# A change to a kernel

A Trainium2 kernel in raw Bass. Each change is traced through the code before it is run; then its result is given, and at the end why.

## The inputs

The reference program's inputs, by name, type and shape:

~~~text
x: float32 [32, 32, 512]
itok_Bx16_0_63: int32 [32, 16]
itok_B_207_1644: int32 [32]
itok_B_0_15: int32 [32]
condB_scale: float32 [32]
itok_Bx4096x4096_0_255: int32 [32, 512, 512]
condB_wscale: float32 [32]
itok_Bx4096_0_255: int32 [32, 512]
condB_bscale: float32 [32]
itok_B_3_7: int32 [32]
_lenS: int32 [32]
L0_cond_Wq: float32 [4096, 512]
L0_cond_Wk: float32 [1024, 512]
L0_cond_Wv: float32 [1024, 512]
L0_cond_Wo: float32 [512, 4096]
L0_cond_q_norm_w: float32 [128]
L0_cond_k_norm_w: float32 [128]
L0_cond_k_cache: float32 [64, 32, 8, 128]
L0_cond_v_cache: float32 [64, 32, 8, 128]
L1_cond_weights: float32 [16, 32, 32]
L2_cond_weight: float32 [512, 512]
L2_cond_bias: float32 [512]
L3_cond_A: float32 [8, 512, 16]
L3_cond_B: float32 [8, 16, 512]
~~~

## The kernel

This version passes the check below. Parts that the changes do not touch are left out, as marked.

~~~python
import numpy as np
import concourse.bass as bass
# ... lines 3 to 8 stand in the diff
ACT = mybir.ActivationFunctionType
AX = mybir.AxisListType
B, S, HID = 32, 32, 512
D, HQ, HK = 128, 32, 8
REP = HQ // HK
# ... lines 14 to 16 left out
P = 128
KC = HID // P
BT = P // S
TILES = B // BT
GH = 2
GROUPS = HK // GH
QH = GH * REP
ROUNDS = GROUPS * TILES
PAIRS = BT * GH
HALF = PAIRS // 2
CH = L // P
PCOLS = (CH + 1) * P
QKV = (QH + 2 * GH) * D
NORMED = QH + GH
CONDS, NAD, RANK = 16, 8, 16
SCALE = 1.0 / float(np.sqrt(D))
EPS = 1e-6
MASKED = -1e30
TWO_PI = 2.0 * np.pi
PI_1 = 6.28125
# ... lines 37 to 44 stand in the diff
    key_pos = np.concatenate([np.arange(L), np.full(S, -2.0 ** 31)]).astype(np.float32)
    inv_freq = (1.0 / np.float32(10000.0) ** (np.arange(0, D, 2, dtype=np.float32) / np.float32(D))).astype(np.float32)
    lane = np.arange(P)
    cols = np.zeros((P, 8), np.float32)
    cols[:, 0] = lane % S
# ... lines 50 to 57 left out
def build(nc, t):
    ctx = ExitStack()
    with ctx:
        def sb(name, shape, dt=F32):
            return ctx.enter_context(nc.sbuf_tensor(name + "_sb", shape, dt))
        def sem(name):
            return ctx.enter_context(nc.semaphore(name))
# ... lines 65 to 80 stand in the diff
        v_new = sb("v_new", [P, BT, GH * D])
        qT = sb("qT", [P, GH, BT, REP * S])
        kT_new = sb("kT_new", [P, GH, P])
        kv = sb("kv", [P, BT, CH, 2 * GH * D])
# ... lines 85 to 87 left out
        probs = sb("probs", [P, 2, PCOLS])
        sums = sb("sums", [P, PAIRS])
# ... lines 90 to 136 stand in the diff
            sp.dma_start(cols[:], t["c_cols"]).then_inc(s["params_in"], 16)
            sp.dma_start(kT[:, 0, 0:B * CH].bitcast(I32), t["tbl_rep"]).then_inc(s["params_in"], 16)
            sp.dma_start(small[:, 0, :].bitcast(I32), t["len_rep"]).then_inc(s["params_in"], 16)
            sp.dma_start(small[:, 1, 0:TILES].bitcast(I32), t["pos_rep"]).then_inc(s["params_in"], 16)
            sp.dma_start(cond_i[:], t["cond_rep"]).then_inc(s["params_in"], 16)
# ... lines 142 to 199 stand in the diff
                    sp.sem_inc(s["sync_waits"], 1)
                    sp.dma_start(t["out"][bass.ds(w * WAVE + j, 1)].rearrange("a p n -> (a p) n"), y[:, j, :]).then_inc(s["out_dma"], 16)
            sp.wait_ge(s["out_dma"], 16 * TILES)
        @block.gpsimd
        def _(po):
            po.memset(probs[:], 0.0).then_inc(s["zeroed"], 1)
# ... lines 206 to 208 left out
            def inverse_root(m1):
                po.wait_ge(s["ssq_done"], m1)
                po.sem_inc(s["pool_waits"], 1)
                po.tensor_scalar(varr[:], ssq[:], 1.0 / D, EPS, ALU.mult, ALU.add).then_inc(s["var_done"], 1)
                po.wait_ge(s["var_done"], m1)
                po.sem_inc(s["pool_waits"], 1)
# ... lines 215 to 221 stand in the diff
                                   ).then_inc(s[f"rows_now_in{b}"], 1)
                    po.wait_ge(s[f"rows_now_in{b}"], n)
                    po.sem_inc(s["pool_waits"], 1)
# ... lines 225 to 229 left out
            for i in range(TILES):
                po.indirect_dma_start(out=mix_all[:, i, :], out_offset=None, in_=t["mix"],
                                      in_offset=bass.IndirectOffsetOnAxis(ap=mix_rows[:, i:i + 1], axis=0)
                                      ).then_inc(s["mix_in"], 16)
            inverse_root(1)
            inverse_root(2)
            with po.Fori(2, ROUNDS) as n:
                gather(n)
                inverse_root(n + 1)
# ... lines 239 to 244 stand in the diff
            nc.scalar.activation(sin_t, sin_t, ACT.Sin)
            nc.scalar.activation(cos_t, cos_t, ACT.Sin).then_inc(s["achain"], 1)
            def take_proj(m, first=False):
                act.wait_ge(s["proj_psum"], 3 * m + 1)
# ... lines 249 to 251 left out
            def take_kv(m, first=False):
                act.wait_ge(s["proj_psum"], 3 * m + 3)
                nc.scalar.copy(qraw[:, QH:NORMED, :].rearrange("p h d -> p (h d)"), bank(MA, GH * D)).then_inc(s["raw_a"], 1)
                if not first:
                    act.wait_ge(s["vnew_in"], m * (16 * BT))
                nc.scalar.copy(v_nat[:], psum[:, 512 * MA + GH * D:512 * (MA + 1)]).then_inc(s["v_sb"], 1)
            def squares(m):
                act.wait_ge(s["raw_v"], m + 1)
# ... lines 260 to 266 stand in the diff
                nc.scalar.copy(qT[:, 0].rearrange("p b (j s) -> p j b s", j=REP),
                               bank(MA).rearrange("p (j b s) -> p j b s", j=REP, b=BT)).then_inc(s["qt_sb_a"], 1)
                act.wait_ge(s["kn_psum"], n + 1)
                nc.scalar.copy(kT_new[:].rearrange("p h k -> p (h k)"), bank(MA, GH * P)).then_inc(s["kn_sb"], 1)
            def keys(n, i):
                act.wait_ge(s["kt_psum"], n * PAIRS + (i + 1))
# ... lines 273 to 282 stand in the diff
                    if i < PAIRS:
                        act.wait_ge(s["s_done"], n * PAIRS + (i + 1))
# ... lines 285 to 290 stand in the diff
                        take_kv(n + 1)
                    if i == 4 and not last:
                        squares(n + 1)
                    if i == 6:
                        take_outputs(n, 0)
                if not last:
                    take_queries(n + 1)
                    keys(n + 1, 0)
                take_outputs(n, 1)
# ... lines 300 to 316 stand in the diff
                for j in range(WAVE):
                    act.wait_ge(s["f_x3tp"], w * WAVE + (j + 1))
                    nc.scalar.copy(x3T[:, j].rearrange("p k n -> p (k n)"), bank(4 + j % 2)).then_inc(s["f_x3ts"], 1)
        @block.vector
        def _(v):
            link = [0]
            def chained(ins):
                link[0] += 1
                ins.then_inc(s["chain"], 1)
                v.wait_ge(s["chain"], link[0])
# ... lines 327 to 339 left out
            HD = D // 2
# ... lines 341 to 344 left out
            for quarter, dst in ((0.0, qrope[:, 0:4, :]), (0.25, qrope[:, 4:8, :])):
# ... lines 346 to 351 left out
                chained(nc.vector.scalar_tensor_tensor(r, turns, -PI_3, r, ALU.mult, ALU.add))
                if quarter:
                    chained(nc.vector.tensor_scalar(r, r, TWO_PI / 4, None, ALU.add))
                ins = nc.vector.tensor_scalar(r, r, PI_F, -PI_F, ALU.min, ALU.max)
# ... lines 356 to 395 stand in the diff
            def add_halves(m):
                v.wait_ge(s["roped"], m + 1)
                nc.vector.tensor_tensor(rope_a[:], rope_a[:], rope_b[:], ALU.add).then_inc(s["rope_add"], 1)
            def normalise(m):
# ... lines 400 to 402 left out
                nc.vector.tensor_tensor(qrope[:], rope_a[:], rstd[:].unsqueeze(2).to_broadcast([P, NORMED, D]),
                                        ALU.mult).then_inc(s["ab_done"], 1)
            def take_queries(n):
                v.wait_ge(s["qt_psum"], 2 * n + 2)
                nc.vector.tensor_copy(qT[:, 1].rearrange("p b (j s) -> p j b s", j=REP),
                                      bank(MB).rearrange("p (j b s) -> p j b s", j=REP, b=BT)).then_inc(s["qt_sb_v"], 1)
# ... lines 409 to 426 stand in the diff
                            v.wait_ge(s["mask_done"], n * BT + (i // GH + 1))
                        if i >= 2:
                            v.wait_ge(s["p_sb"], n * PAIRS + (i - 1))
                        else:
                            v.wait_ge(s["p_sb"], n * PAIRS)
                        v.wait_ge(s["s_psum"], n * PAIRS + (i + 1))
                        v.sem_inc(s["vector_waits"], 1)
                        nc.vector.tensor_tensor_reduce(out=sc[:, i % 2, :], in0=psum[:, 512 * SC:512 * SC + KEYS],
                                                       in1=mask[:, i // GH, :], scale=-SCALE, scalar=3e38,
                                                       op0=ALU.add, op1=ALU.min,
                                                       accum_out=bias[:, i % 2:i % 2 + 1]).then_inc(s["s_done"], 1)
                    if 1 <= i <= PAIRS:
# ... lines 439 to 441 left out
                        else:
                            v.wait_ge(s["pv_done"], n * PAIRS)
                        v.wait_ge(s["pt_psum"], n * PAIRS + (j + 1))
                        nc.vector.tensor_copy(pT[:, j % 2, :], psum[:, 512 * PT:512 * PT + PCOLS]).then_inc(s["pt_sb"], 1)
                    if not last and i >= 2 and i % GH == 0:
# ... lines 447 to 452 stand in the diff
                            v.wait_ge(s["dw_done"], n)
# ... lines 454 to 469 stand in the diff
                        prepare_tail()
# ... lines 471 to 476 stand in the diff
                v.wait_ge(s["rows_v"], 2 * n + (half + 1))
                v.wait_ge(s["pv_done"], n * PAIRS + HALF * (half + 1))
                nc.vector.tensor_tensor(o_nat[:], bank(O).rearrange("p (i d) -> p i d", i=HALF),
                                        inv[:, HALF * half:HALF * (half + 1)].unsqueeze(2).to_broadcast([P, HALF, D]),
                                        ALU.mult).then_inc(s["o_sb"], 1)
            prepared = [0]
            def prepare(ins):
                prepared[0] += 1
# ... lines 485 to 492 stand in the diff
                for b in range(BT):
                    r = slice(S * b, S * (b + 1))
                    prepare(nc.vector.tensor_tensor(mix[r, :, S * b:S * (b + 1)], mix_all[r],
                                                    ident[r, S * b:S * (b + 1)].unsqueeze(1).to_broadcast([S, TILES, S]), ALU.add))
# ... lines 497 to 515 stand in the diff
                v.wait_ge(s["f_x3s"], (w + 1) * WAVE)
                v.wait_ge(s["out_dma"], w * (16 * WAVE))
                for j in range(WAVE):
                    v.wait_ge(s["f_yp"], w * WAVE + (j + 1))
                    nc.vector.tensor_tensor(y[:, j, :], bank(7 - j % 2), x3[:, j, :], ALU.add).then_inc(s["f_out"], 1)
        @block.tensor
# ... lines 522 to 539 stand in the diff
                if h == 0:
                    pe.wait_ge(s[f"kv_in{b}"], (n + 1) * (16 * CH))
                pe.wait_ge(s["kt_sb"], n * PAIRS + i)
                for c in range(CH):
                    ins = nc.tensor.transpose(bank(KT)[:, P * c:P * (c + 1)], kv[:, b, c, D * h:D * (h + 1)], ident[:])
                ins.then_inc(s["kt_psum"], 1)
            def queries(n, first=False):
                pe.wait_ge(s["ab_done"], n + 1)
                pe.wait_ge(s["v_sb"], n + 1)
                for j in range(REP):
                    ins = nc.tensor.transpose(bank(MA)[:, P * j:P * (j + 1)], qrope[:, j, :], ident[:])
# ... lines 551 to 553 left out
                for j in range(REP):
                    ins = nc.tensor.transpose(bank(MB)[:, P * j:P * (j + 1)], qrope[:, REP + j, :], ident[:])
                ins.then_inc(s["qt_psum"], 1)
                pe.wait_ge(s["qt_sb_a"], n + 1)
                for h in range(GH):
                    ins = nc.tensor.transpose(bank(MA)[:, P * h:P * (h + 1)], qrope[:, QH + h, :], ident[:])
# ... lines 560 to 565 left out
            def round_(n, last, first=False):
                for i in range(PAIRS + 2):
# ... lines 568 to 579 left out
                    if 1 <= i <= PAIRS:
# ... lines 581 to 583 left out
                        for c in range(CH + 1):
                            ins = nc.tensor.transpose(psum[:, 512 * PT + P * c:512 * PT + P * (c + 1)],
                                                      probs[:, j % 2, P * c:P * (c + 1)], ident[:])
                        ins.then_inc(s["pt_psum"], 1)
                    if i >= 2:
# ... lines 589 to 595 left out
                        for c in range(CH + 1):
                            vals = kv[:, b, c, D * (GH + h):D * (GH + h + 1)] if c < CH else v_new[:, b, D * h:D * (h + 1)]
                            ins = mm(bank(O)[:, D * (j % HALF):D * (j % HALF + 1)], pT[:, j % 2, P * c:P * (c + 1)], vals,
# ... lines 599 to 610 left out
                if not last:
                    queries(n + 1)
                    keys(n + 1, 0)
# ... lines 614 to 622 stand in the diff
                if half and not last:
                    pe.wait_ge(s["qt_sb_v"], n + 2)
                elif half:
                    pe.wait_ge(s["ot_sb"], 2 * n + 1)
                for j in range(HALF):
                    ins = nc.tensor.transpose(bank(MB)[:, P * j:P * (j + 1)], o_nat[:, j, :], ident[:])
# ... lines 629 to 633 left out
            output_projection(ROUNDS - 1)
            pe.wait_ge(s["wdone"], 1)
            pe.wait_ge(s["pt_sb"], ROUNDS * PAIRS)
            pe.wait_ge(s["o_sb"], 2 * ROUNDS)
# ... lines 638 to 644 stand in the diff
                        ins = mm(bank(j % 2)[:, P * k:P * (k + 1)], x1_now[:, j, P * k:P * (k + 1)],
                                 mix[:, bass.ds(w * WAVE + j, 1), :].rearrange("p a n -> p (a n)"), start=True, stop=True)
                    ins.then_inc(s["f_x2p"], 1)
                pe.wait_ge(s["tail_p"], TAIL_STEPS)
                for j in range(WAVE):
# ... lines 650 to 652 left out
                    for k in range(KC):
                        ins = mm(bank(2 + j % 2), x2T[:, j, k, :], wT[:, k, :], start=(k == 0), stop=(k == KC - 1))
                    ins.then_inc(s["f_x3p"], 1)
                for j in range(WAVE):
# ... lines 657 to 659 left out
                    for k in range(KC):
                        ins = nc.tensor.transpose(bank(4 + j % 2)[:, P * k:P * (k + 1)], x3[:, j, P * k:P * (k + 1)], ident[:])
                    ins.then_inc(s["f_x3tp"], 1)
                for j in range(WAVE):
# ... lines 664 to 666 left out
                    for k in range(KC):
                        ins = mm(bank(6)[:, P * j:P * (j + 1)], bT[:, k, :], x3T[:, j, k, :], start=(k == 0), stop=(k == KC - 1))
# ... lines 669 to 674 left out
def kernel(x, itok_Bx16_0_63, itok_B_207_1644, itok_B_0_15, condB_scale, itok_Bx4096x4096_0_255, condB_wscale,
# ... lines 676 to 692 left out
    arrays = {
# ... lines 694 to 698 left out
        "scale_rep": rep(condB_scale),
        "wscale_rep": rep(condB_wscale),
# ... lines 701 to 707 stand in the diff
        "kv": np.concatenate([cache(L0_cond_k_cache), cache(L0_cond_v_cache)], axis=2).reshape(GROUPS * PAGES * PSIZE, -1),
        "mix": np.asarray(L1_cond_weights).reshape(CONDS * S, S),
        "weightT": np.asarray(L2_cond_weight).reshape(HID, KC, P).transpose(2, 1, 0),
        "bias_rep": rep(L2_cond_bias),
# ... lines 712 to 716 left out
        "B_all": np.asarray(L3_cond_B).reshape(NAD * RANK, KC, P).transpose(2, 1, 0),
        "aid_rep": rep(np.repeat(np.asarray(itok_B_3_7), S)),
    }
    arrays = {k: np.ascontiguousarray(a) for k, a in arrays.items()}
# ... lines 721 to 726 stand in the diff
~~~

## The check

Each version is built for the chip and then run in the instruction-level simulator with its race detector on. The run must end, and the outputs must be finite and agree with the reference within bounds. A version can fail by a data race, a semaphore race, a deadlock, NaN or inf, wrong values, a read of memory that it has not written, or a refusal by the build. The simulator fills memory that was never written with NaN and refuses most reads of bytes that still belong to an earlier tile.

## Change 1, to the kernel above

~~~diff
--- before.py
+++ after.py
@@ -3,6 +3,7 @@
 from concourse import mybir
 from contextlib import ExitStack
 F32 = mybir.dt.float32
+F32R = mybir.dt.float32r
 I32 = mybir.dt.int32
 BF16 = mybir.dt.bfloat16
 ALU = mybir.AluOpType
@@ -37,8 +38,11 @@
 PI_2 = float(np.float32(np.round((TWO_PI - PI_1) * 2.0 ** 22) / 2.0 ** 22))
 PI_3 = float(TWO_PI - PI_1 - PI_2)
 WAVE = 4
+W_STEPS = (5, 7, 9)
+WO_STEPS = (4, 7)
+WO_PARTS = 2
 WAVES = TILES // WAVE
-TAIL_STEPS = 3 + BT + 2 + KC
+TAIL_STEPS = 4 + BT + 2 + KC
 ROUNDER = 1.5 * 2.0 ** 23
 PI_F = 3.1415925
 def constants():
@@ -65,16 +69,19 @@
         ident = sb("ident", [P, P])
         key_pos = sb("key_pos", [P, KEYS])
         cols = sb("cols", [P, 8])
-        acc = sb("acc", [P, TILES, HID])
-        wqkv = sb("wqkv", [P, KC, QKV])
-        wo = sb("wo", [P, QH, HID])
-        xT = sb("xT", [P, KC, P])
+        acc = sb("acc", [P, HID])
+        w_hi = sb("w_hi", [P, KC, QKV], F32R)
+        w_lo = sb("w_lo", [P, KC, QKV], F32R)
+        wo_hi = sb("wo_hi", [P, QH, HID], F32R)
+        wo_lo = sb("wo_lo", [P, QH, HID], F32R)
+        x_in = sb("x_in", [P, KC, P])
+        x_hi = sb("x_hi", [P, KC, P], F32R)
+        x_lo = sb("x_lo", [P, KC, P], F32R)
         qraw = sb("qraw", [P, NORMED, D])
         rope_a = sb("rope_a", [P, NORMED, D])
         rope_b = sb("rope_b", [P, NORMED, D])
         qrope = sb("qrope", [P, NORMED, D])
         ssq = sb("ssq", [P, NORMED])
-        squared = sb("squared", [P, NORMED, D])
         rstd = sb("rstd", [P, NORMED])
         varr = sb("varr", [P, NORMED])
         v_nat = sb("v_nat", [P, GH * D])
@@ -90,47 +97,54 @@
         inv = sb("inv", [P, PAIRS])
         pT = sb("pT", [P, 2, PCOLS])
         o_nat = sb("o_nat", [P, HALF, D])
-        oT = sb("oT", [P, QH, BT, S])
+        oT_hi = sb("oT_hi", [P, QH, BT, S], F32R)
+        oT_lo = sb("oT_lo", [P, QH, BT, S], F32R)
         page_rows = sb("page_rows", [P, GROUPS, B * CH], I32)
         rows_now = sb("rows_now", [P, BT, CH], I32)
         lens = sb("lens", [P, B])
         mask = sb("mask", [P, BT, KEYS], BF16)
-        rope_c = sb("rope_c", [P, TILES, 2, D])
-        rope_s = sb("rope_s", [P, TILES, 2, D])
+        rope = sb("rope", [P, 4, D])
         wT = sb("wT", [P, KC, HID])
         wq_in = sb("wq_in", [P, KC * HID], I32)
         dscale = sb("dscale", [P, B])
         small = sb("small", [P, 8, B])
-        bias_row = sb("bias_row", [P, HID])
         psum = ctx.enter_context(nc.psum_tensor("psum", [P, 8 * 512], F32))
         def bank(b, n=512):
             return psum[:, 512 * b:512 * b + n]
         SC, PT, KT, O, MA, MB = 0, 2, 4, 5, 6, 7
         names = """consts_in params_in big_in rows_ready tabs_in xt_in w_in w1_in w2_in wo_in vnew_in wq_loaded
-            pool_waits vector_waits sync_waits kv_in0 kv_in1 kv_in2 kv_in3 kv_used0 kv_used1 kv_used2 kv_used3 zeroed rows_now_in0 rows_now_in1 rows_now_in2 rows_now_in3 mix_in rows_v angles
+            x_hi_done x_lo_done w_hi_done w_lo_done wo_hi_done wo_lo_done w_parts wo_parts ropes_made ropes_out rope_in stream_in acc_in acc_out x1_in ot_hi
+            pool_waits vector_waits sync_waits kv_in0 kv_in1 kv_in2 kv_in3 kv_used0 kv_used1 kv_used2 kv_used3 zeroed
+            rows_now_in0 rows_now_in1 rows_now_in2 rows_now_in3 mix_in rows_v angles
             kt_psum kt_sb s_psum s_done p_sb pt_psum pt_sb pv_done o_sb ot_psum ot_sb
             qt_psum qt_sb_a qt_sb_v kn_psum kn_sb proj_psum raw_a raw_v v_sb
             sq_done ssq_done rstd_done ab_done roped rope_add mask_done lens_now_in var_done
             wo_psum acc_done dw_now dw_done chain achain
-            bq_psum cond_in l1_in f_cp f_x2p f_x2s f_x3p f_x3s f_x3tp f_x3ts f_bxp f_bxs f_yp f_out out_dma bias_done wdone tail_p""".split()
+            bq_psum cond_in l1_in f_x2p f_x2s f_x3p f_x3s f_x3tp f_x3ts f_bxp f_bxs f_yp f_out out_dma bias_done wdone tail_p""".split()
         s = {n: sem(n) for n in names}
         bcol = sb("bcol", [P, 8])
         mix_all = sb("mix_all", [P, TILES, S])
         cond_i = sb("cond_i", [P, TILES], I32)
         mix_rows = sb("mix_rows", [P, TILES], I32)
-        aid_i = sb("aid_i", [P, B * S], I32)
-        x1_now, x2T, x3, x3T = (kv[:, j] for j in range(4))
+        stage = wq_in[:].bitcast(F32)
+        w_stage = stage.rearrange("p (k n) -> p k n", k=KC)
+        wo_stage = stage.rearrange("p (h n) -> p h n", h=QH // WO_PARTS)
+        w_stages = [w_stage, kv[:, 0], kv[:, 1]]
+        ropes = kv[:, BT // 2:BT].rearrange("p b c (f d) -> p (b c) f d", f=4)
+        x2T, x3, x3T, y = (kv[:, j] for j in range(4))
         x2T = x2T.rearrange("p t (k n) -> p t k n", k=KC)
         x3T = x3T.rearrange("p t (k n) -> p t k n", k=KC)
-        y = wo[:, 0:WAVE, :]
-        bx = wo[:, WAVE, :].rearrange("p (t n) -> p t n", t=WAVE)
-        mix = aid_i[:].bitcast(F32).rearrange("p (t n) -> p t n", t=TILES)
-        bT = wqkv[:, 0, 0:KC * P].rearrange("p (k r) -> p k r", k=KC)
-        aT = wqkv[:, 1, 0:HID]
-        adapter = wqkv[:, 2, 0:B * S]
-        bq_i = wqkv[0:B, 3, 0:HID].bitcast(I32)
-        bq_f = wqkv[0:B, 3, HID:2 * HID]
-        wb = wqkv[0:B, 3, 2 * HID:2 * HID + P]
+        bx = o_nat
+        x1_now = stage.rearrange("p (t n) -> p t n", t=WAVE)
+        bT = qraw[:, 0:4, :]
+        aT = qraw[:, 4:8, :].rearrange("p h d -> p (h d)")
+        adapter = rope_a[:, 0:8, :].rearrange("p h d -> p (h d)")
+        aid_i = rope_b[:, 0:8, :].rearrange("p h d -> p (h d)").bitcast(I32)
+        mix = rope_b[:, 0:8, :]
+        bias_row = qrope[:, 0:4, :].rearrange("p h d -> p (h d)")
+        bq_f = qrope[0:B, 4:8, :].rearrange("p h d -> p (h d)")
+        wb = qrope[0:B, 8, :]
+        bq_i = rope[0:B].rearrange("p f d -> p (f d)").bitcast(I32)
         block = ctx.enter_context(nc.Block())
         @block.sync
         def _(sp):
@@ -142,58 +156,114 @@
             sp.dma_start(rope_a[:, 0, 0:D // 2], t["c_inv_freq"]).then_inc(s["params_in"], 16)
             sp.dma_start(rope_a[:, 1, :], t["q_norm_rep"]).then_inc(s["params_in"], 16)
             sp.dma_start(rope_a[:, 2, :], t["k_norm_rep"]).then_inc(s["params_in"], 16)
-            sp.dma_start(xT[:], t["xT"][0]).then_inc(s["xt_in"], 16)
+            sp.dma_start(x_in[:], t["xT"][0]).then_inc(s["xt_in"], 16)
             for part in range(3):
                 cs = slice(512 * part, 512 * (part + 1))
-                sp.dma_start(wqkv[:, :, cs], t["wqkv"][0][:, :, cs]).then_inc(s[("w_in", "w1_in", "w2_in")[part]], 16)
+                sp.dma_start(w_stages[part], t["wqkv"][0][:, :, cs]).then_inc(s[("w_in", "w1_in", "w2_in")[part]], 16)
             sp.dma_start(ident[:], t["c_ident"]).then_inc(s["consts_in"], 16)
             sp.dma_start(key_pos[:], t["c_key_pos"]).then_inc(s["big_in"], 16)
             sp.dma_start(small[:, 2, :], t["scale_rep"]).then_inc(s["big_in"], 16)
             sp.dma_start(small[:, 3, :], t["wscale_rep"]).then_inc(s["big_in"], 16)
             sp.dma_start(small[:, 4, :].bitcast(I32), t["zp_rep"]).then_inc(s["big_in"], 16)
             sp.dma_start(wT[:], t["weightT"]).then_inc(s["big_in"], 16)
-            sp.dma_start(bias_row[:], t["bias_rep"]).then_inc(s["big_in"], 16)
-            sp.dma_start(acc[:], t["x_nat"]).then_inc(s["big_in"], 16)
-            sp.dma_start(wo[:], t["wo"][0]).then_inc(s["wo_in"], 16)
+            sp.dma_start(t["stream"], t["x_nat"]).then_inc(s["stream_in"], 16)
+            sp.wait_ge(s["ropes_made"], 1)
+            sp.dma_start(t["ropes"], ropes.rearrange("p t f d -> p (t f d)")).then_inc(s["ropes_out"], 16)
             sp.wait_ge(s["zeroed"], 2)
-            def load_round(m, i):
-                sp.wait_ge(s["proj_psum"], m * 3)
+            def load_round(m, i, store=True, load=True, new_group=None):
+                sp.wait_ge(s["x_lo_done"], m)
                 sp.sem_inc(s["sync_waits"], 1)
-                sp.dma_start(xT[:], t["xT"][bass.ds(i, 1)].rearrange("a p k n -> p (a k) n")).then_inc(s["xt_in"], 16)
-                deltas_and_values(m - 1)
-            def deltas_and_values(m):
-                sp.wait_ge(s["dw_done"], m)
+                sp.dma_start(x_in[:], t["xT"][bass.ds(i, 1)].rearrange("a p k n -> p (a k) n")).then_inc(s["xt_in"], 16)
+                if store:
+                    store_stream(m - 3, i + (TILES - 3))
+                if load:
+                    load_stream(m - 2, i + (TILES - 2))
+                if new_group is not None:
+                    load_weights(new_group)
+                load_deltas(m - 1)
+                sp.wait_ge(s["roped"], m)
                 sp.sem_inc(s["sync_waits"], 1)
+                sp.dma_start(rope[:].rearrange("p f d -> p (f d)"), t["ropes"][:, bass.ds(i * (4 * D), 4 * D)]).then_inc(s["rope_in"], 16)
+                load_values(m - 1)
+            def load_weights(g):
+                sp.wait_ge(s["dw_done"], g * TILES - 1)
+                sp.sem_inc(s["sync_waits"], 1)
+                for part in range(3):
+                    if part:
+                        sp.wait_ge(s["w_lo_done"], g * 3 + part)
+                        sp.sem_inc(s["sync_waits"], 1)
+                    sp.dma_start(w_stage, t["wqkv"][bass.ds(g, 1), :, :, 512 * part:512 * (part + 1)].rearrange("a p k n -> p (a k) n")
+                                 ).then_inc(s["w_parts"], 16)
+                sp.wait_ge(s["w_lo_done"], g * 3 + 3)
+                sp.sem_inc(s["sync_waits"], 1)
+            def load_output_weights(g):
+                sp.wait_ge(s["dw_done"], g * TILES + 1)
+                sp.sem_inc(s["sync_waits"], 1)
+                for part in range(WO_PARTS):
+                    if part:
+                        sp.wait_ge(s["wo_lo_done"], g * WO_PARTS + part)
+                        sp.sem_inc(s["sync_waits"], 1)
+                    hs = slice(QH // WO_PARTS * part, QH // WO_PARTS * (part + 1))
+                    sp.dma_start(wo_stage, t["wo"][bass.ds(g, 1), :, hs, :].rearrange("a p h n -> p (a h) n")).then_inc(s["wo_parts"], 16)
+                sp.wait_ge(s["wo_lo_done"], (g + 1) * WO_PARTS)
+                sp.sem_inc(s["sync_waits"], 1)
+            def store_stream(n, i):
+                sp.wait_ge(s["acc_done"], n + 1)
+                sp.sem_inc(s["sync_waits"], 1)
+                sp.dma_start(t["stream"][bass.ds(i % TILES, 1)].rearrange("a p n -> (a p) n"), acc[:]).then_inc(s["acc_out"], 16)
+            def load_stream(n, i, first=False):
+                if not first:
+                    sp.wait_ge(s["acc_out"], n * 16)
+                    sp.sem_inc(s["sync_waits"], 1)
+                sp.dma_start(acc[:], t["stream"][bass.ds(i % TILES, 1)].rearrange("a p n -> (a p) n")).then_inc(s["acc_in"], 16)
+            def load_deltas(m):
+                if not (isinstance(m, int) and m == 0):
+                    sp.wait_ge(s["dw_done"], m)
+                    sp.sem_inc(s["sync_waits"], 1)
+                else:
+                    sp.wait_ge(s["w_lo_done"], 1)
                 sp.dma_start(wq_in[:], t["wq"][bass.ds(m, 1)].rearrange("a p n -> (a p) n")).then_inc(s["wq_loaded"], 16)
+            def load_values(m):
                 sp.wait_ge(s["v_sb"], m + 1)
                 sp.sem_inc(s["sync_waits"], 1)
-                sp.wait_ge(s["pv_done"], m * PAIRS)
-                sp.sem_inc(s["sync_waits"], 1)
+                if not (isinstance(m, int) and m == 0):
+                    sp.wait_ge(s["pv_done"], m * PAIRS)
+                    sp.sem_inc(s["sync_waits"], 1)
                 for b in range(BT):
                     sp.dma_start(v_new[0:S, b, :], v_nat[S * b:S * (b + 1), :]).then_inc(s["vnew_in"], 16)
-            with sp.Fori(1, TILES) as i:
+            load_round(1, 1, store=False, load=False)
+            sp.wait_ge(s["stream_in"], 16)
+            load_stream(0, 0, True)
+            load_output_weights(0)
+            load_round(2, 2, store=False, load=False)
+            with sp.Fori(3, TILES) as i:
                 load_round(i, i)
             with sp.Fori(1, GROUPS) as g:
-                sp.wait_ge(s["proj_psum"], g * (3 * TILES))
-                sp.sem_inc(s["sync_waits"], 1)
-                sp.dma_start(wqkv[:], t["wqkv"][bass.ds(g, 1)].rearrange("a p k n -> p (a k) n")).then_inc(s["w_in"], 16)
-                sp.wait_ge(s["w_in"], g * 16 + 16)
-                sp.sem_inc(s["sync_waits"], 1)
-                load_round(g * TILES, 0)
+                load_round(g * TILES, 0, new_group=g)
                 load_round(g * TILES + 1, 1)
-                sp.wait_ge(s["wo_psum"], g * TILES)
-                sp.sem_inc(s["sync_waits"], 1)
-                sp.dma_start(wo[:], t["wo"][bass.ds(g, 1)].rearrange("a p h n -> p (a h) n")).then_inc(s["wo_in"], 16)
+                load_output_weights(g)
                 with sp.Fori(2, TILES) as i:
                     load_round(g * TILES + i, i)
-            deltas_and_values(ROUNDS - 1)
-            sp.wait_ge(s["proj_psum"], 3 * ROUNDS)
+            store_stream(ROUNDS - 3, ROUNDS - 3)
+            load_stream(ROUNDS - 2, ROUNDS - 2)
+            load_deltas(ROUNDS - 1)
+            load_values(ROUNDS - 1)
+            sp.wait_ge(s["kn_psum"], ROUNDS)
             sp.dma_start(bT, t["B_all"]).then_inc(s["tabs_in"], 16)
             sp.dma_start(aT, t["A_all"]).then_inc(s["tabs_in"], 16)
-            sp.dma_start(aid_i[:], t["aid_rep"]).then_inc(s["tabs_in"], 16)
+            sp.dma_start(aid_i, t["aid_rep"]).then_inc(s["tabs_in"], 16)
             sp.dma_start(bq_i, t["bq"]).then_inc(s["tabs_in"], 16)
             sp.dma_start(bcol[0:B, 0:1], t["scale_col"]).then_inc(s["tabs_in"], 16)
             sp.dma_start(bcol[0:B, 1:2], t["bscale_col"]).then_inc(s["tabs_in"], 16)
+            sp.dma_start(bias_row, t["bias_rep"]).then_inc(s["tabs_in"], 16)
+            sp.wait_ge(s["dw_done"], ROUNDS)
+            sp.dma_start(x1_now, t["stream"][0:WAVE].rearrange("t p n -> p t n")).then_inc(s["x1_in"], 16)
+            store_stream(ROUNDS - 2, ROUNDS - 2)
+            load_stream(ROUNDS - 1, ROUNDS - 1)
+            store_stream(ROUNDS - 1, ROUNDS - 1)
+            sp.wait_ge(s["acc_out"], 16 * ROUNDS)
+            sp.wait_ge(s["f_x2p"], WAVE)
+            sp.dma_start(x1_now, t["stream"][WAVE:2 * WAVE].rearrange("t p n -> p t n")).then_inc(s["x1_in"], 16)
             with sp.Fori(0, WAVES) as w:
                 for j in range(WAVE):
                     sp.wait_ge(s["f_out"], w * WAVE + (j + 1))
@@ -215,7 +285,13 @@
                 po.tensor_tensor(rstd[:], varr[:], cols[:, 2:3].to_broadcast([P, NORMED]), ALU.pow).then_inc(s["rstd_done"], 1)
             def gather(n, first=False):
                 for b in range(BT):
-                    if not first:
+                    if first:
+                        if b < 2:
+                            po.wait_ge(s["w_lo_done"], b + 2)
+                        elif b == 2:
+                            po.wait_ge(s["ropes_out"], 16)
+                            po.wait_ge(s["roped"], 1)
+                    else:
                         po.wait_ge(s[f"kv_used{b}"], n - 1)
                         po.sem_inc(s["pool_waits"], 1)
                     po.tensor_copy(rows_now[:, b, :], rows[:, bass.ds((n - 1) * (BT * CH) + b * CH, CH)]
@@ -239,6 +315,21 @@
             gather(ROUNDS)
         @block.scalar
         def _(act):
+            def split_tokens(m):
+                act.wait_ge(s["xt_in"], 16 * (m + 1))
+                if not (isinstance(m, int) and m == 0):
+                    act.wait_ge(s["proj_psum"], 3 * m)
+                nc.scalar.copy(x_hi[:], x_in[:]).then_inc(s["x_hi_done"], 1)
+            def split_weights(part, landed=w_stage):
+                cs = slice(512 * part, 512 * (part + 1))
+                nc.scalar.copy(w_hi[:, :, cs], landed).then_inc(s["w_hi_done"], 1)
+            def split_output_weights(part):
+                hs = slice(QH // WO_PARTS * part, QH // WO_PARTS * (part + 1))
+                nc.scalar.copy(wo_hi[:, hs, :], wo_stage).then_inc(s["wo_hi_done"], 1)
+            split_tokens(0)
+            for part, landed in enumerate(("w_in", "w1_in", "w2_in")):
+                act.wait_ge(s[landed], 16)
+                split_weights(part, w_stages[part])
             sin_t = qrope[:, 0:4, :].rearrange("p h d -> p (h d)")
             cos_t = qrope[:, 4:8, :].rearrange("p h d -> p (h d)")
             act.wait_ge(s["angles"], 1)
@@ -260,7 +351,7 @@
                 act.wait_ge(s["raw_a"], 2 * m + 2)
                 act.wait_ge(s["rstd_done"], m)
                 for h in range(NORMED):
-                    ins = nc.scalar.activation(squared[:, h, :], qraw[:, h, :], ACT.Square, accum_out=ssq[:, h:h + 1])
+                    ins = nc.scalar.activation(qrope[:, h, :], qraw[:, h, :], ACT.Square, accum_out=ssq[:, h:h + 1])
                 ins.then_inc(s["ssq_done"], 1)
             def take_queries(n):
                 act.wait_ge(s["qt_psum"], 2 * n + 1)
@@ -273,10 +364,11 @@
                 nc.scalar.copy(kT[:, i % 2, :], bank(KT)).then_inc(s["kt_sb"], 1)
             take_proj(0, True)
             take_kv(0, True)
+            act.wait_ge(s["ropes_made"], 1)
             squares(0)
             take_queries(0)
             keys(0, 0)
-            def round_(n, last):
+            def round_(n, last=False, new_group=None, new_outputs=None):
                 for i in range(PAIRS + 2):
                     if i + 1 < PAIRS:
                         keys(n, i + 1)
@@ -285,6 +377,16 @@
                         act.wait_ge(s["pt_psum"], n * PAIRS + (i - 1 if i >= 2 else 0))
                         nc.scalar.activation(probs[:, i % 2, 0:KEYS], sc[:, i % 2, :], ACT.Exp, bias=bias[:, i % 2:i % 2 + 1],
                                              scale=-1.0, accum_out=sums[:, i:i + 1]).then_inc(s["p_sb"], 1)
+                    if i == 0 and not last:
+                        split_tokens(n + 1)
+                    if new_group is not None and i in W_STEPS:
+                        part = W_STEPS.index(i)
+                        act.wait_ge(s["w_parts"], (new_group - 1) * 48 + 16 * (part + 1))
+                        split_weights(part)
+                    if new_outputs is not None and i in WO_STEPS:
+                        part = WO_STEPS.index(i)
+                        act.wait_ge(s["wo_parts"], new_outputs * (16 * WO_PARTS) + 16 * (part + 1))
+                        split_output_weights(part)
                     if i == 1 and not last:
                         take_proj(n + 1)
                     if i == 3 and not last:
@@ -300,17 +402,20 @@
             def take_outputs(n, half):
                 act.wait_ge(s["ot_psum"], 2 * n + (half + 1))
                 nb = BT // 2
-                nc.scalar.copy(oT[:, :, nb * half:nb * (half + 1), :].rearrange("p h b s -> p b h s"),
-                               bank(MB).rearrange("p (b h s) -> p b h s", b=nb, h=QH)).then_inc(s["ot_sb"], 1)
-            with act.Fori(0, ROUNDS - 1) as n:
-                round_(n, False)
-            round_(ROUNDS - 1, True)
+                nc.scalar.copy(oT_hi[:, :, nb * half:nb * (half + 1), :].rearrange("p h b s -> p b h s"),
+                               bank(MB).rearrange("p (b h s) -> p b h s", b=nb, h=QH)).then_inc(s["ot_hi"], 1)
+            round_(0, new_outputs=0)
+            with act.Fori(0, GROUPS - 1) as g:
+                with act.Fori(1, TILES - 2) as i:
+                    round_(g * TILES + i)
+                round_(g * TILES + (TILES - 2), new_group=g + 1)
+                round_(g * TILES + (TILES - 1))
+                round_(g * TILES + TILES, new_outputs=g + 1)
+            with act.Fori(ROUNDS - TILES + 1, ROUNDS - 1) as n:
+                round_(n)
+            round_(ROUNDS - 1, last=True)
             act.wait_ge(s["pv_done"], ROUNDS * PAIRS)
             with act.Fori(0, WAVES) as w:
-                act.wait_ge(s["acc_done"], w + (ROUNDS - WAVES + 1))
-                act.wait_ge(s["f_x2p"], w * WAVE)
-                for j in range(WAVE):
-                    nc.scalar.copy(x1_now[:, j, :], acc[:, bass.ds(w * WAVE + j, 1), :].rearrange("p a n -> p (a n)")).then_inc(s["f_cp"], 1)
                 for j in range(WAVE):
                     act.wait_ge(s["f_x2p"], w * WAVE + (j + 1))
                     nc.scalar.copy(x2T[:, j].rearrange("p k n -> p (k n)"), bank(j % 2)).then_inc(s["f_x2s"], 1)
@@ -356,40 +461,60 @@
                 if not quarter:
                     chained(ins)
             ins.then_inc(s["angles"], 1)
+            def split_tokens(m):
+                v.wait_ge(s["x_hi_done"], m + 1)
+                nc.vector.tensor_tensor(x_lo[:], x_in[:], x_hi[:].bitcast(F32), ALU.subtract).then_inc(s["x_lo_done"], 1)
+            def split_weights(part, landed=w_stage):
+                cs = slice(512 * part, 512 * (part + 1))
+                nc.vector.tensor_tensor(w_lo[:, :, cs], landed, w_hi[:, :, cs].bitcast(F32),
+                                        ALU.subtract).then_inc(s["w_lo_done"], 1)
+            def split_output_weights(part):
+                hs = slice(QH // WO_PARTS * part, QH // WO_PARTS * (part + 1))
+                nc.vector.tensor_tensor(wo_lo[:, hs, :], wo_stage, wo_hi[:, hs, :].bitcast(F32),
+                                        ALU.subtract).then_inc(s["wo_lo_done"], 1)
+            split_tokens(0)
+            for part in range(3):
+                v.wait_ge(s["w_hi_done"], part + 1)
+                split_weights(part, w_stages[part])
             v.wait_ge(s["achain"], 1)
             sin_t = qrope[:, 0:4, :].rearrange("p h d -> p (h d)").rearrange("p (t d) -> p t d", t=TILES)
             cos_t = qrope[:, 4:8, :].rearrange("p h d -> p (h d)").rearrange("p (t d) -> p t d", t=TILES)
             for kind in range(2):
                 w1 = rope_a[:, 1 + kind, 0:HD].unsqueeze(1).to_broadcast([P, TILES, HD])
                 w2 = rope_a[:, 1 + kind, HD:D].unsqueeze(1).to_broadcast([P, TILES, HD])
-                chained(nc.vector.tensor_tensor(rope_c[:, :, kind, 0:HD], cos_t, w1, ALU.mult))
-                chained(nc.vector.tensor_tensor(rope_c[:, :, kind, HD:D], cos_t, w2, ALU.mult))
-                chained(nc.vector.scalar_tensor_tensor(rope_s[:, :, kind, 0:HD], sin_t, -1.0, w2, ALU.mult, ALU.mult))
-                chained(nc.vector.tensor_tensor(rope_s[:, :, kind, HD:D], sin_t, w1, ALU.mult))
+                chained(nc.vector.tensor_tensor(ropes[:, :, kind, 0:HD], cos_t, w1, ALU.mult))
+                chained(nc.vector.tensor_tensor(ropes[:, :, kind, HD:D], cos_t, w2, ALU.mult))
+                chained(nc.vector.scalar_tensor_tensor(ropes[:, :, 2 + kind, 0:HD], sin_t, -1.0, w2, ALU.mult, ALU.mult))
+                last_factors = nc.vector.tensor_tensor(ropes[:, :, 2 + kind, HD:D], sin_t, w1, ALU.mult)
+                if kind == 0:
+                    chained(last_factors)
+            last_factors.then_inc(s["ropes_made"], 1)
+            v.wait_ge(s["ropes_made"], 1)
             def delta_scales():
-                v.wait_ge(s["big_in"], 16 * 7)
+                v.wait_ge(s["big_in"], 16 * 5)
                 chained(nc.vector.tensor_tensor(dscale[:], small[:, 2, :], small[:, 3, :], ALU.mult))
                 chained(nc.vector.tensor_copy(small[:, 5, :], small[:, 4, :].bitcast(I32)))
                 chained(nc.vector.tensor_tensor(small[:, 6, :], small[:, 5, :], small[:, 2, :], ALU.mult))
                 chained(nc.vector.tensor_reduce(small[:, 7, 0:1], small[:, 6, :], AX.X, ALU.add))
                 chained(nc.vector.tensor_scalar(wT[:], wT[:], small[:, 7, 0:1], None, ALU.add))
-                chained(nc.vector.tensor_scalar(bias_row[:], bias_row[:], small[:, 7, 0:1], None, ALU.add))
             def take_proj(m, first=False):
                 v.wait_ge(s["proj_psum"], 3 * m + 2)
                 if not first:
                     v.wait_ge(s["roped"], m)
                 nc.vector.tensor_copy(qraw[:, REP:QH, :].rearrange("p h d -> p (h d)"), bank(MB)).then_inc(s["raw_v"], 1)
-            def rotate(m, tile):
+            def rotate(m, factors):
                 v.wait_ge(s["raw_a"], 2 * m + 2)
                 v.wait_ge(s["raw_v"], m + 1)
                 v.wait_ge(s["ab_done"], m)
+                if factors is rope:
+                    v.wait_ge(s["rope_in"], 16 * m)
                 for kind, lo, hi in ((0, 0, QH), (1, QH, NORMED)):
                     n_h = hi - lo
-                    c = rope_c[:, tile, kind, :].rearrange("p a d -> p (a d)").unsqueeze(1).to_broadcast([P, n_h, D])
+                    c = factors[:, kind, :].unsqueeze(1).to_broadcast([P, n_h, D])
                     nc.vector.tensor_tensor(rope_a[:, lo:hi, :], qraw[:, lo:hi, :], c, ALU.mult)
                     for half in range(2):
                         other = 1 - half
-                        sn = rope_s[:, tile, kind, HD * half:HD * (half + 1)].rearrange("p a d -> p (a d)").unsqueeze(1).to_broadcast([P, n_h, HD])
+                        sn = factors[:, 2 + kind, HD * half:HD * (half + 1)].unsqueeze(1).to_broadcast([P, n_h, HD])
                         ins = nc.vector.tensor_tensor(rope_b[:, lo:hi, HD * half:HD * (half + 1)],
                                                       qraw[:, lo:hi, HD * other:HD * (other + 1)], sn, ALU.mult)
                 ins.then_inc(s["roped"], 1)
@@ -409,18 +534,18 @@
             def set_mask(b, batch):
                 nc.vector.tensor_scalar(mask[:, b, :], key_pos[:], lens[:, batch], MASKED, ALU.is_ge, ALU.mult).then_inc(s["mask_done"], 1)
             take_proj(0, True)
-            rotate(0, slice(0, 1))
+            rotate(0, ropes[:, 0])
             add_halves(0)
-            v.wait_ge(s["big_in"], 16 * 7)
+            v.wait_ge(s["big_in"], 16 * 5)
             for b in range(BT):
                 set_mask(b, slice(b, b + 1))
             normalise(0)
             take_queries(0)
             def add_output(n):
                 v.wait_ge(s["wo_psum"], n + 1)
-                a = acc[:, bass.ds(n % TILES, 1), :].rearrange("p a n -> p (a n)")
-                nc.vector.tensor_tensor(a, bank(MB), a, ALU.add).then_inc(s["acc_done"], 1)
-            def round_(n, next_tile, last, first=False):
+                v.wait_ge(s["acc_in"], 16 * (n + 1))
+                nc.vector.tensor_tensor(acc[:], bank(MB), acc[:], ALU.add).then_inc(s["acc_done"], 1)
+            def round_(n, last=False, first=False, new_group=None, new_outputs=None):
                 for i in range(PAIRS + 2):
                     if i < PAIRS:
                         if i % GH == 0:
@@ -447,6 +572,11 @@
                         b = i // GH - 1
                         set_mask(b, bass.ds((n + 1) % TILES * BT + b, 1))
                     if i == 0:
+                        if not last:
+                            split_tokens(n + 1)
+                        if not first:
+                            add_output(n - 1)
+                    if i == 2:
                         if first:
                             delta_scales()
                         else:
@@ -454,16 +584,24 @@
                         v.wait_ge(s["wq_loaded"], 16 * (n + 1))
                         wflat = wT[:].rearrange("p k n -> p (k n)")
                         nc.vector.scalar_tensor_tensor(wflat, wq_in[:], dscale[:, bass.ds(n, 1)], wflat, ALU.mult, ALU.add).then_inc(s["dw_done"], 1)
-                        if not first:
-                            add_output(n - 1)
+                    if new_group is not None and i in W_STEPS:
+                        part = W_STEPS.index(i)
+                        v.wait_ge(s["w_hi_done"], new_group * 3 + (part + 1))
+                        split_weights(part)
+                    if new_outputs is not None and i in WO_STEPS:
+                        part = WO_STEPS.index(i)
+                        v.wait_ge(s["wo_hi_done"], new_outputs * WO_PARTS + (part + 1))
+                        split_output_weights(part)
                     if i == 3 and not last:
                         take_proj(n + 1)
                     if i == 4 and not last:
-                        rotate(n + 1, next_tile)
+                        rotate(n + 1, rope)
                     if i == 5 and not last:
                         add_halves(n + 1)
                     if i == 5:
                         outputs(n, 0)
+                    if i == 7:
+                        low_outputs(n, 0)
                     if i == 7 and not last:
                         normalise(n + 1)
                     if i == 3 and last:
@@ -471,6 +609,15 @@
                 outputs(n, 1)
                 if not last:
                     take_queries(n + 1)
+                low_outputs(n, 1)
+            def low_outputs(n, half):
+                v.wait_ge(s["ot_hi"], 2 * n + (half + 1))
+                nb = BT // 2
+                bs = slice(nb * half, nb * (half + 1))
+                nc.vector.tensor_tensor(oT_lo[:, :, bs, :].rearrange("p h b s -> p b h s"),
+                                        bank(MB).rearrange("p (b h s) -> p b h s", b=nb, h=QH),
+                                        oT_hi[:, :, bs, :].bitcast(F32).rearrange("p h b s -> p b h s"),
+                                        ALU.subtract).then_inc(s["ot_sb"], 1)
             def outputs(n, half):
                 v.wait_ge(s["p_sb"], n * PAIRS + HALF * (half + 1))
                 nc.vector.reciprocal(inv[:, HALF * half:HALF * (half + 1)], sums[:, HALF * half:HALF * (half + 1)]).then_inc(s["rows_v"], 1)
@@ -485,8 +632,9 @@
                 ins.then_inc(s["tail_p"], 1)
                 v.wait_ge(s["tail_p"], prepared[0])
             def prepare_tail():
-                v.wait_ge(s["tabs_in"], 16 * 6)
-                prepare(nc.vector.tensor_copy(adapter, aid_i[:]))
+                v.wait_ge(s["tabs_in"], 16 * 7)
+                prepare(nc.vector.tensor_scalar(bias_row, bias_row, small[:, 7, 0:1], None, ALU.add))
+                prepare(nc.vector.tensor_copy(adapter, aid_i))
                 prepare(nc.vector.tensor_scalar(adapter, adapter, cols[:, 1:2], None, ALU.is_equal))
                 v.wait_ge(s["mix_in"], 16 * TILES)
                 prepare(nc.vector.tensor_copy(mix, ident[:].unsqueeze(1).to_broadcast([P, TILES, P])))
@@ -497,19 +645,25 @@
                 prepare(nc.vector.tensor_copy(bq_f, bq_i))
                 prepare(nc.vector.tensor_tensor(bcol[0:B, 3:4], bcol[0:B, 0:1], bcol[0:B, 1:2], ALU.mult))
                 nc.vector.tensor_copy(wb, bcol[0:B, 3:4].to_broadcast([B, P])).then_inc(s["wdone"], 1)
-            round_(0, slice(1, 2), False, True)
-            with v.Fori(1, ROUNDS - 1) as n:
-                round_(n, bass.ds((n + 1) % TILES, 1), False)
-            round_(ROUNDS - 1, None, True)
+            round_(0, new_outputs=0, first=True)
+            with v.Fori(0, GROUPS - 1) as g:
+                with v.Fori(1, TILES - 2) as i:
+                    round_(g * TILES + i)
+                round_(g * TILES + (TILES - 2), new_group=g + 1)
+                round_(g * TILES + (TILES - 1))
+                round_(g * TILES + TILES, new_outputs=g + 1)
+            with v.Fori(ROUNDS - TILES + 1, ROUNDS - 1) as n:
+                round_(n)
+            round_(ROUNDS - 1, last=True)
             for k in range(KC):
                 prepare(nc.vector.tensor_tensor(wT[:, k, P * k:P * (k + 1)], wT[:, k, P * k:P * (k + 1)], ident[:], ALU.add))
             add_output(ROUNDS - 1)
             v.wait_ge(s["bq_psum"], 1)
-            prepare(nc.vector.tensor_tensor(bias_row[:], bank(5), bias_row[:], ALU.add))
+            prepare(nc.vector.tensor_tensor(bias_row, bank(5), bias_row, ALU.add))
             with v.Fori(0, WAVES) as w:
                 for j in range(WAVE):
                     v.wait_ge(s["f_x3p"], w * WAVE + (j + 1))
-                    nc.vector.tensor_tensor(x3[:, j, :], bank(2 + j % 2), bias_row[:], ALU.add).then_inc(s["f_x3s"], 1)
+                    nc.vector.tensor_tensor(x3[:, j, :], bank(2 + j % 2), bias_row, ALU.add).then_inc(s["f_x3s"], 1)
                 v.wait_ge(s["f_bxp"], w + 1)
                 nc.vector.tensor_tensor(bx.rearrange("p t n -> p (t n)"), bank(6), adapter[:, bass.ds(w * (WAVE * P), WAVE * P)],
                                         ALU.mult).then_inc(s["f_bxs"], 1)
@@ -522,18 +676,19 @@
         def _(pe):
             mm = nc.tensor.matmul
             def project(m, part, first=False, second=False):
-                if first:
-                    pe.wait_ge(s[("w_in", "w1_in", "w2_in")[part]], 16)
+                pe.wait_ge(s["w_lo_done"], m // TILES * 3 + (part + 1))
                 if part == 0:
-                    pe.wait_ge(s["xt_in"], 16 * (m + 1))
+                    pe.wait_ge(s["x_lo_done"], m + 1)
                 elif part == 1:
                     if not (first or second):
                         pe.wait_ge(s["acc_done"], m - 1)
                 else:
                     pe.wait_ge(s["raw_a"], 2 * m + 1)
+                out, cs = bank(MB if part == 1 else MA), slice(512 * part, 512 * (part + 1))
                 for k in range(KC):
-                    ins = mm(bank(MB if part == 1 else MA), xT[:, k, :], wqkv[:, k, 512 * part:512 * (part + 1)],
-                             start=(k == 0), stop=(k == KC - 1))
+                    mm(out, x_hi[:, k, :], w_hi[:, k, cs], start=(k == 0), stop=False)
+                    mm(out, x_hi[:, k, :], w_lo[:, k, cs], start=False, stop=False)
+                    ins = mm(out, x_lo[:, k, :], w_hi[:, k, cs], start=False, stop=(k == KC - 1))
                 ins.then_inc(s["proj_psum"], 1)
             def keys(n, i):
                 b, h = divmod(i, GH)
@@ -614,9 +769,12 @@
                 outputs(n, 1, last)
             def output_projection(n):
                 pe.wait_ge(s["ot_sb"], 2 * n + 2)
-                pe.wait_ge(s["wo_in"], (n // TILES + 1) * 16)
+                pe.wait_ge(s["wo_lo_done"], (n // TILES + 1) * WO_PARTS)
                 for h in range(QH):
-                    ins = mm(bank(MB), oT[:, h].rearrange("p b s -> p (b s)"), wo[:, h, :], start=(h == 0), stop=(h == QH - 1))
+                    o_hi, o_lo = (part[:, h].rearrange("p b s -> p (b s)") for part in (oT_hi, oT_lo))
+                    mm(bank(MB), o_hi, wo_hi[:, h, :], start=(h == 0), stop=False)
+                    mm(bank(MB), o_hi, wo_lo[:, h, :], start=False, stop=False)
+                    ins = mm(bank(MB), o_lo, wo_hi[:, h, :], start=False, stop=(h == QH - 1))
                 ins.then_inc(s["wo_psum"], 1)
             def outputs(n, half, last=False):
                 pe.wait_ge(s["o_sb"], 2 * n + (half + 1))
@@ -638,7 +796,8 @@
             mm(bank(5), wb, bq_f, start=True, stop=True).then_inc(s["bq_psum"], 1)
             with pe.Fori(0, WAVES) as w:
                 for j in range(WAVE):
-                    pe.wait_ge(s["f_cp"], w * WAVE + (j + 1))
+                    if j == 0:
+                        pe.wait_ge(s["x1_in"], w * 16 + 16)
                     if j >= 2:
                         pe.wait_ge(s["f_x2s"], w * WAVE + (j - 1))
                     for k in range(KC):
@@ -701,7 +860,7 @@
         "zp_rep": rep(_lenS),
         "q_norm_rep": rep(L0_cond_q_norm_w),
         "k_norm_rep": rep(L0_cond_k_norm_w),
-        "x_nat": x.reshape(TILES, P, HID).transpose(1, 0, 2),
+        "x_nat": x.reshape(TILES, P, HID),
         "xT": x.reshape(TILES, P, KC, P).transpose(0, 3, 2, 1),
         "wqkv": np.concatenate([weights(L0_cond_Wq, HQ), weights(L0_cond_Wk, HK), weights(L0_cond_Wv, HK)], axis=3),
         "wo": np.asarray(L0_cond_Wo).reshape(HID, GROUPS, QH, D).transpose(1, 3, 2, 0),
@@ -721,6 +880,8 @@
     nc = bacc.Bacc("TRN2", target_bir_lowering=False, num_devices=1)
     tensors = {k: nc.dram_tensor(k, a.shape, mybir.dt.from_np(a.dtype), kind="ExternalInput").ap() for k, a in arrays.items()}
     tensors["out"] = nc.dram_tensor("out", (TILES, P, HID), F32, kind="ExternalOutput").ap()
+    tensors["stream"] = nc.dram_tensor("stream", (TILES, P, HID), F32, kind="Internal").ap()
+    tensors["ropes"] = nc.dram_tensor("ropes", (P, TILES * 4 * D), F32, kind="Internal").ap()
     build(nc, tensors)
     r = run_bass_kernel_spmd(nc, [arrays], core_ids=[0])
     return r.results[0]["out"].reshape(B, S, HID)
~~~

### Trace

**Step 1. Hunks in order.**
- Constants: F32R, `W_STEPS`, `WO_STEPS`, `WO_PARTS`, and `TAIL_STEPS` raised by one.
- Buffers: `acc` shrinks to one tile. The weights, tokens and `oT` split into hi and lo. `squared`, `bias_row` and `aid_i` stop being allocations, and `rope` replaces `rope_c` and `rope_s`.
- Aliases: `stage` lies on `wq_in`, `w_stages[1]` and `w_stages[2]` on `kv[:,0:2]`, `ropes` on `kv[:,2:4]`. Most tail views lie on `qraw`, `rope_a`, `rope_b`, `qrope` and `rope`.
- Sync: staging loads, DRAM `stream` and `ropes`, and new round loads.
- Pool: waits in the first gather.
- Scalar and vector: splits, `ot_hi`/`low_outputs`, and loops by group.
- Tensor: three matmuls per product, and `x1_in`.
- Host: `x_nat` layout and two Internal DRAM tensors.

**Step 2. Does SBUF still fit?** The staging shapes require CH = KC = 4, so L = 512, KEYS = 544 and PCOLS = 640. In bytes per partition:
- ident, key_pos, cols, acc: 4768
- w: 49152; wo: 32768; x: 6144
- qraw, rope_a, rope_b, qrope: 20480; the statistics: 120
- v_nat, v_new, qT, kT_new: 10240
- kv: 32768
- kT 4096, sc 4352 and bias 8, if these are the omitted lines
- probs and pT: 10240; sums and inv: 64
- o_nat: 2048; oT: 8192
- page_rows, rows_now, lens: 2240
- mask 4352; rope 2048; wT and wq_in 16384
- dscale and small 1152; bcol, mix_all and the indices 1120

The sum is 212736. The Trainium skill gives 224 KiB less 16 KiB of scratch, which is about 208 KiB. It fits, with a thin margin. Three declarations are unseen, so some doubt stays.

**Step 3. Are the new operands legal?** Each matmul has both operands F32R, N = 512 and one bank. The hi tiles come from `nc.scalar.copy` into F32R. The lo tiles come from `tensor_tensor` into F32R, reading hi through `.bitcast(F32)`. `low_outputs` has only one PSUM input. `start` is true only on the first matmul of each group. Nothing here is illegal.

**Step 4. Startup aliases of `kv`.** `w_stages[1]` is `kv[:,0]`. Gather b=0 waits for `w_lo_done` 2, and b=1 for 3, which are the last readers of those parts. Gather b=2 waits for `ropes_out` 16 and `roped` 1, so both the store and `rotate(0, ropes[:, 0])` have read the bytes. The SBUF side of `ropes` is covered, on the Pool queue.

**Step 5. Who orders the DRAM side of `ropes`?** The writer is `sp.dma_start(t["ropes"], ropes...).then_inc(s["ropes_out"], 16)`, issued after `ropes_made` 1. The first reader is in `load_round(1, 1, store=False, load=False)`: `sp.dma_start(rope[:]..., t["ropes"][:, bass.ds(i * (4 * D), 4 * D)])`, columns 512 to 1023 on all partitions. Those columns belong to the table just stored. Between the two, SP waits on:
- `zeroed` 2
- `x_lo_done` 1
- `w_lo_done` 1, in `load_deltas(0)`
- `roped` 1

None of these is `ropes_out`. `stream_in` is waited for before its own first load, but that line comes after this call and concerns another tensor.

**Step 6. Could `ropes_out` reach SP indirectly?** The semaphore is new, so every wait on it is in the diff, and the only one is in Pool's first gather at b == 2. The next line there is `po.wait_ge(s["roped"], 1)`. Whatever Pool does after that wait needs `roped` 1 already, so it cannot be a cause of `roped` 1. The other awaited values come from the vector engine's startup splits (`x_lo_done`, `w_lo_done`) and from Pool memsets that predate the semaphore (`zeroed`). `rotate(0)` waits on `raw_a`, `raw_v` and `ab_done` 0, fed by projections that wait on the splits. Omitted startup lines cannot alter this: even a wait on `kv_in0` lies before Pool's b == 2.

**Step 7. Does the shared SP queue order them?** The Trainium skill, on DMA, says that two DMAs through the same engine and queue are not ordered for a write followed by a read, and that the completion semaphore is the only ordering. The store is likely to land first in time, since projection 0 runs in between, but no edge requires it. The DRAM read of `ropes` for round 1 therefore races with its write.

**Step 8. The DRAM stream.** `load_stream(0)` follows `stream_in` 16. For n = 1, `store_stream(0)` waits for `acc_done` 1 and the load waits for `acc_out` 16. Round 8's tile was stored from round 0, long counted by then. In the tail, x1 rows 0 to 3 come from rounds 24 to 27. `load_stream(30)` has already waited for 480, that is, 30 stores. These are ordered.

**Step 9. Progress through round 0 and a group change.** In round 0, `dw_done` 1 comes at i=2. SP then loads wo part 0. Both engines split it at i=4, and `wo_lo_done` 1 frees the stage for part 1 at i=7. `load_round(2)` follows, and its x is needed at round 1, i=0. For g=1, SP waits for `dw_done` 7, reached at round 6, i=2. Parts are split at i = 5, 7 and 9 of round 6 with targets 4, 5 and 6. Scalar has run `take_kv(7)` before i=5, so projection 7 has finished reading the old weights. In round 8, `dw_done` 9 follows `add_output(7)`, so wo is free. The last group counts alike, with no cycle.

**Step 10. Single-buffered `rope` and `acc`.** The load of rope m waits for `roped` m, and `rotate(m)` waits for `rope_in` 16m; `roped` m implies that the previous load finished, so no increments mix. `acc` alternates store, load and add in the same manner. `w_parts` and `wo_parts` have one DMA in flight at a time.

**Step 11. Tail.** `bT` and its neighbours load after `kn_psum` 32, behind the last transposes of `qrope` and the last reads of `qraw`. `aid_i` is copied into `adapter` before `mix` overwrites it. The added bias preparation matches `4 + BT + 2 + KC`. The second x1 load waits for `f_x2p` 4, by which time PE has seen the first.

**Step 12. Weighing.** The handoffs traced in steps 4 and 8 to 11 close. The DRAM handoff of `ropes` does not: its completion is awaited only on Pool, while SP issues the read, and no path joins them before `roped` 1. The missing edge exists on every schedule, and it is met during startup. The forecast is a data race on `t["ropes"]`. The doubts are whether the detector treats one queue's DMAs as ordered, and the thin SBUF margin.

Verdict before the run: it fails with a data race (chance of passing: 22 in 100).

### Result

The version failed with a data race.

~~~text
RaceCondition: Single-core race (core 0)
READ(ropes) without proper synchronization with prior op WRITE(ropes) that updates ropes_out to 16, but this READ only waited on ropes_out >= 0. Both are SDMA packets (numbered per (queue, engine) ring, over the whole run, in the order their producers registered them): prior is packets on HWDGE queue of SP (qSPDynamicHW) engines 0,1,2,3,4,5,6,7,8,9,10,11,12,13,14,15 (#19 on engine 0); current is packets on HWDGE queue of SP (qSPDynamicHW) engines 0,1,2,3,4,5,6,7,8,9,10,11,12,13,14,15 (#22 on engine 0): same ring (engine 0), but no packet from #19 up to (not including) #22 carries DMB, and a bi [cut]
Prior Instruction I-72 :  SP DMACopy wait:S[ropes_made]>=1 out=[dt.float32@ropes_set:[[4096, 128], [1, 4096]]] in=[dt.float32@kv_sb_set+4096:[[8192, 128], [1, 4096]]] queue=qSPDynamicHW mode=Copy oob_is_err=True cce_op=AluOpType.bypass single_packet=False ant_dge_precooked=True  update:S[ropes_out]+=16
Current Instruction I-81 :  SP DMACopy out=[dt.float32@rope_sb_set:[[512, 128], [1, 512]]] in=[dt.float32@ropes_set+512:[[4096, 128], [1, 512]]] queue=qSPDynamicHW mode=Copy oob_is_err=True cce_op=AluOpType.bypass single_packet=False ant_dge_precooked=True  update:S[rope_in]+=16
~~~

## Trying a fix

Steps 5 to 7 found this fault: I-72 stores `ropes` and raises `ropes_out` to 16, and I-81 reads at offset 512 having waited only for `ropes_out >= 0`. SP needs its own wait for 16 before `load_round(1, 1, ...)`, which covers every later read too.

~~~diff
--- before.py
+++ after.py
@@ -170,4 +170,5 @@
             sp.wait_ge(s["ropes_made"], 1)
             sp.dma_start(t["ropes"], ropes.rearrange("p t f d -> p (t f d)")).then_inc(s["ropes_out"], 16)
+            sp.wait_ge(s["ropes_out"], 16)
             sp.wait_ge(s["zeroed"], 2)
             def load_round(m, i, store=True, load=True, new_group=None):
~~~

The full count of the only DMA on `ropes_out` now precedes every SP read of the table. The store needs only `ropes_made`, already awaited, so the wait can close no cycle; the Pool wait for the same count stays valid, and no buffer is added. The `stream` transfers carry their own waits on `stream_in` and `acc_out`. The risk left is a second fault in the later rounds or the tail, which this early race hid, or left-out tensor lines. Chance of passing: 80 in 100.

The patched version passed the check.

The run confirms that SP's wait on `ropes_out` cures the fault and that no second fault hid behind it in the simulator; the patched version was not run on a chip. The wait stands before `zeroed`, so round 1's token load and the first `load_deltas` now wait for the store to complete as well. A wait inside `load_round`, just before the `rope` load, would leave those two free of it.

## Why change 1 failed

The deciding rule is the Trainium skill's on DMA: the same engine and queue do not order a read behind a write, and only the full completion count does. The kernel before the change kept `rope_c` and `rope_s` in SBUF, so it had no such round trip. A chip has no such order either and could load stale factors; not run.

The trace in hindsight. The forecast was right, and steps 5 to 7 decided it. Step 7's aside, that the store is likely to land first because projection 0 runs in between, does not hold: the waits of `project` are on the splits and on `raw_a`, none of which needs `ropes_made`, so projection 0 may be over before the store is issued. The verdict did not rest on it. Step 2's sum recounts to 212736; it rested on unseen declarations of `kT`, `sc` and `bias`. The run reached the simulator, so the build accepted the space and the operands of step 3. Step 12's doubt about one queue's DMAs is settled by the message for this pair: the checker does not take the read as ordered behind the write. The patched version, which adds only the one wait, bears out the handoffs closed in steps 4 and 8 to 11 as far as the simulator checks them.

To carry over. When a change moves a table from SBUF out to DRAM and loads it back, find the wait for the full count of the store's completion semaphore, on the engine that issues the first load or on another whose later signal that engine awaits before the load. A wait on another engine that does not lead back to that load, or the shared DMA queue, does not order the pair.
